# Moving the query and context bf16 splitting for all tiles ahead of the main attention pipeline, with per-tile part buffers, new store semaphores and spread-out weight loads

A Trainium2 kernel in raw Bass, reviewed for correctness before it was run.

## The reference

~~~python
import numpy as np
import jax
import jax.numpy as jnp
def _softmax(x, axis=-1):
    return jax.nn.softmax(x, axis=axis)
def _gelu(x):
    return jax.nn.gelu(x, approximate=True)
def _silu(x):
    return jax.nn.silu(x)
def _sigmoid(x):
    return jax.nn.sigmoid(x)
def _layernorm(x, axis=-1, eps=1e-05):
    m = jnp.mean(x, axis=axis, keepdims=True)
    v = jnp.var(x, axis=axis, keepdims=True)
    return (x - m) / jnp.sqrt(v + eps)
def _scatter_add(tgt, idx, src, axis=0):
    return tgt.at[idx].add(src)
def _segment_sum(src, seg, n):
    return jax.ops.segment_sum(src, seg, n)
kernel_name = 'mk_xattn_ffn_d1_seqx_r8_8a0d96'
def setup_inputs(seed: int=0):
    np.random.seed(seed)
    _w = jnp.asarray
    def _rec_inputs():
        import jax
        import jax.numpy as jnp
        _rk = jax.random.key(seed)
        x = 7.22e-05 + 1 * jax.random.normal(jax.random.fold_in(_rk, 1), (16, 64, 256), jnp.float32)
        _lenS = 64 - jax.random.randint(jax.random.fold_in(_rk, 7), (16,), 0, max(1, 64 // 4) + 1, jnp.int32)
        _lenS2 = 64 - jax.random.randint(jax.random.fold_in(_rk, 8), (16,), 0, max(1, 64 // 4) + 1, jnp.int32)
        _ctx_2048P = jax.random.normal(jax.random.fold_in(_rk, 11), (16, 16, 256), jnp.float32)
        _ctx_2048c = jax.random.dirichlet(jax.random.fold_in(_rk, 511), 0.3 * jnp.ones((16,), jnp.float32), (16, 64))
        _ctx_2048t = jnp.einsum('bsk,bkd->bsd', _ctx_2048c, _ctx_2048P)
        _ctx_2048t = _ctx_2048t * jax.lax.rsqrt(jnp.mean(jnp.square(_ctx_2048t)) + 1e-12) * 0.953939
        ctx_2048 = 4.13588e-05 + 0.999923 * (_ctx_2048t + 0.3 * jax.random.normal(jax.random.fold_in(_rk, 611), (16, 64, 256), jnp.float32))
        return (x, ctx_2048)
    x, ctx_2048 = _rec_inputs()
    def _L0_xattn_setup():
        import jax, jax.numpy as jnp
        import numpy as np
        N_HEAD = 8
        key = jax.random.key(seed)
        k1, k2, k3 = jax.random.split(key, 3)
        B, D, L = (4, 128, 256)
        q = jax.random.normal(k1, (B, D, L), dtype=jnp.float32)
        k = jax.random.normal(k2, (B, D, L), dtype=jnp.float32)
        v = jax.random.normal(k3, (B, D, L), dtype=jnp.float32)
        gamma = jnp.ones((), dtype=jnp.float32)
        return {'q': q, 'k': k, 'v': v, 'gamma': gamma}
    _L0_xattn_all = _L0_xattn_setup()
    _L0_xattn_in = {k: v for k, v in _L0_xattn_all.items() if k in ('gamma',)}
    del _L0_xattn_all
    def _L0_ffn_setup():
        import jax, jax.numpy as jnp
        import numpy as np
        EPS = 1e-05
        RMS_EPS = 1e-06
        def activation_quant(x, num_bits=8):
            qn = -2 ** (num_bits - 1)
            qp = 2 ** (num_bits - 1) - 1
            xf = x.astype(jnp.float32)
            s = qp / jnp.clip(jnp.max(jnp.abs(xf), axis=-1, keepdims=True), EPS, None)
            return (jnp.clip(jnp.round(xf * s), qn, qp) / s).astype(x.dtype)
        def weight_quant(w):
            wf = w.astype(jnp.float32)
            s = 1.0 / jnp.clip(jnp.mean(jnp.abs(wf)), EPS, None)
            return (jnp.clip(jnp.round(wf * s), -1.0, 1.0) / s).astype(w.dtype)
        def bit_linear(x, w):
            qx = x + jax.lax.stop_gradient(activation_quant(x) - x)
            qw = w + jax.lax.stop_gradient(weight_quant(w) - w)
            return jnp.einsum('bsh,oh->bso', qx, qw)
        def rms_norm(x, weight, eps=RMS_EPS):
            xf = x.astype(jnp.float32)
            var = jnp.mean(xf * xf, axis=-1, keepdims=True)
            return weight * (xf * jax.lax.rsqrt(var + eps)).astype(x.dtype)
        key = jax.random.key(seed)
        k1, k2, k3, k4 = jax.random.split(key, 4)
        B, S, H, I = (2, 256, 256, 1024)
        scale = 1.0 / np.sqrt(H)
        return {'x': jax.random.normal(k1, (B, S, H), dtype=jnp.float32), 'w_gate': jax.random.normal(k2, (I, H), dtype=jnp.float32) * scale, 'w_up': jax.random.normal(k3, (I, H), dtype=jnp.float32) * scale, 'w_down': jax.random.normal(k4, (H, I), dtype=jnp.float32) * (1.0 / np.sqrt(I)), 'ln_weight': jnp.ones((I,), dtype=jnp.float32)}
    _L0_ffn_all = _L0_ffn_setup()
    _L0_ffn_in = {k: v for k, v in _L0_ffn_all.items() if k in ('w_gate', 'w_up', 'w_down', 'ln_weight')}
    del _L0_ffn_all
    return {'x': x, 'ctx_2048': ctx_2048, 'L0_xattn_gamma': _L0_xattn_in['gamma'], 'L0_ffn_w_gate': _L0_ffn_in['w_gate'], 'L0_ffn_w_up': _L0_ffn_in['w_up'], 'L0_ffn_w_down': _L0_ffn_in['w_down'], 'L0_ffn_ln_weight': _L0_ffn_in['ln_weight']}
def reference(x, ctx_2048, L0_xattn_gamma, L0_ffn_w_gate, L0_ffn_w_up, L0_ffn_w_down, L0_ffn_ln_weight):
    import jax
    import jax.numpy as jnp
    def _L0_xattn_ref(q, k, v, gamma):
        import jax, jax.numpy as jnp
        import numpy as np
        N_HEAD = 8
        B, Dq, Lq = q.shape
        Dv, Lk = (v.shape[-2], v.shape[-1])
        h = N_HEAD
        dq = Dq // h
        dv = Dv // h
        qh = q.reshape(B, h, dq, Lq)
        kh = k.reshape(B, h, dq, Lk)
        vh = v.reshape(B, h, dv, Lk)
        scale = 1.0 / jnp.sqrt(jnp.asarray(dq, dtype=q.dtype))
        qk = jnp.einsum('bhdq,bhdl->bhql', qh, kh) * scale
        sm = jax.nn.softmax(qk, axis=-1)
        ret = jnp.einsum('bhql,bhdl->bhdq', sm, vh)
        ret = ret.reshape(B, Dv, Lq)
        return gamma * ret
    def _L0_ffn_ref(x, w_gate, w_up, w_down, ln_weight):
        import jax, jax.numpy as jnp
        import numpy as np
        EPS = 1e-05
        RMS_EPS = 1e-06
        def activation_quant(x, num_bits=8):
            qn = -2 ** (num_bits - 1)
            qp = 2 ** (num_bits - 1) - 1
            xf = x.astype(jnp.float32)
            s = qp / jnp.clip(jnp.max(jnp.abs(xf), axis=-1, keepdims=True), EPS, None)
            return (jnp.clip(jnp.round(xf * s), qn, qp) / s).astype(x.dtype)
        def weight_quant(w):
            wf = w.astype(jnp.float32)
            s = 1.0 / jnp.clip(jnp.mean(jnp.abs(wf)), EPS, None)
            return (jnp.clip(jnp.round(wf * s), -1.0, 1.0) / s).astype(w.dtype)
        def bit_linear(x, w):
            qx = x + jax.lax.stop_gradient(activation_quant(x) - x)
            qw = w + jax.lax.stop_gradient(weight_quant(w) - w)
            return jnp.einsum('bsh,oh->bso', qx, qw)
        def rms_norm(x, weight, eps=RMS_EPS):
            xf = x.astype(jnp.float32)
            var = jnp.mean(xf * xf, axis=-1, keepdims=True)
            return weight * (xf * jax.lax.rsqrt(var + eps)).astype(x.dtype)
        h = jax.nn.silu(bit_linear(x, w_gate)) * bit_linear(x, w_up)
        h = rms_norm(h, ln_weight)
        return bit_linear(h, w_down)
    x = x + _L0_xattn_ref(_layernorm(x, axis=-1), ctx_2048, ctx_2048, L0_xattn_gamma)
    x = x + _L0_ffn_ref(_layernorm(x, axis=-1), L0_ffn_w_gate, L0_ffn_w_up, L0_ffn_w_down, L0_ffn_ln_weight)
    return x
_drawn_inputs = setup_inputs
def setup_inputs(seed=0):
    import zlib
    import numpy as np
    out = dict(_drawn_inputs(seed))
    spreads = {'L0_ffn_ln_weight': (1.0, 0.2)}
    factors = {}
    for name, (base, spread) in spreads.items():
        noise = np.random.default_rng([zlib.crc32(name.encode()), seed]).standard_normal(out[name].shape)
        drawn = base * np.exp(spread * noise) if base else spread * noise
        out[name] = jnp.asarray(drawn.astype(out[name].dtype))
    for name, factor in factors.items():
        out[name] = (out[name] * factor).astype(out[name].dtype)
    return out
~~~

## The kernel before

This version passed the check below.

Parts that the change does not touch are left out, as marked.

~~~python
from contextlib import ExitStack
import concourse.bass as bass
from concourse import mybir
ALU = mybir.AluOpType
ACT = mybir.ActivationFunctionType
AX = mybir.AxisListType
F32 = mybir.dt.float32
BF16 = mybir.dt.bfloat16
P = 128
B, D, L = 16, 64, 256
HEADS = 8
DH = D // HEADS
ROWS = B * D
T = ROWS // P
BH = P // DH
HALF = BH // 2
HID = 1024
PARTS = 3
REP = DH * PARTS
STACK = REP * PARTS
STACK_M = STACK + PARTS
A_BANKS = 3
MBUF = 4
QT, LT, KC = L // P, L // P, L // P
IC = HID // P
NBUF = 3
LAG = 14
RING = 8
GROUP = 4
SCALE = float(DH) ** -0.5
EPS = 1e-5
RMS_EPS = 1e-6
QP = 127.0
ROUND = 12582912.0
N_W = float(HID * L)
DMA = 16
PE_CTX, PE_M, PE_OTR, PE_RET, PE_ATR = 15, 21, 64, 70, 82
PE_G0, PE_G1, PE_HTR0, PE_HTR1, PE_DOWN = 86, 88, 105, 108, 113
ACT_QK1, ACT_QK2, ACT_CTX, ACT_M, ACT_O, ACT_AQ, ACT_AT = -43, -37, 16, 20, 62, 79, 82
ACT_T0, ACT_T1, ACT_SQ, ACT_HQ, ACT_H0, ACT_H1 = 86, 87, 93, 101, 107, 108
DVE_DEN, DVE_NORM, DVE_X1, DVE_LN, DVE_AGGR, DVE_XN, DVE_AMAX = 64, 66, 69, 69, 70, 73, 73
DVE_GU0, DVE_H0, DVE_GU1, DVE_H1, DVE_HMAX, DVE_OUT = 88, 88, 89, 90, 95, 113
POOL_XHAT, POOL_QK1, POOL_QK3, POOL_M, POOL_RSTD = -41, -38, -33, 21, 71
POOL_A, POOL_HW0, POOL_HW1, POOL_CR, POOL_H = 77, 97, 100, 100, 101
SP_STORE, SP_LOAD, SP_OUT = -38, -27, 119
ACT_WS, WS_STEP, PE_W, DVE_W, POOL_WQ, DVE_WQ, WQ_STEP = 40, 4, 51, 51, 52, 54, 5
PE_WB, WB_STEP, WB_LAG = 56, 2, 0
BANK_CTX, BANK_M, BANK_OTR, BANK_RET, BANK_ATR, BANK_HTR0, BANK_HTR1, BANK_DOWN, BANK_W = 1, 1, 0, 0, 1, 0, 1, 0, 0
FIRST = -BH
PV_LAG = 2
PERIOD = 2 * BH
LAST = (PERIOD * (T - 1) + SP_OUT) // 2 + 2
N = BH * T
def tile_at(m, r):
    u, rest = divmod(m - r, PERIOD)
    return u if rest == 0 and 0 <= u < T else None
def half_at(m, r):
    k, rest = divmod(m - r, PERIOD // 2)
    return k if rest == 0 and 0 <= k < 2 * T else None
def unit(n):
    t, i = divmod(n, BH)
    return t, i, HALF * (i // HALF) + 2 * (i % GROUP) + (i % HALF) // GROUP
def build(nc, x, ctx_in, gamma, w_gate, w_up, w_down, ln_weight, out):
    q_scratch = nc.dram_tensor("q_scratch", (T, DH, PARTS, BH, L), BF16, kind="Internal").ap()
    k_scratch = nc.dram_tensor("k_scratch", (T, DH, PARTS, BH, L), BF16, kind="Internal").ap()
    x_rows = x.rearrange("(g b) d l -> g (b d) l", g=T)
    ctx_rows = ctx_in.rearrange("(g b) d l -> g (b d) l", g=T)
    out_rows = out.rearrange("(g b) d l -> g (b d) l", g=T)
    with ExitStack() as ctx:
        def sb(name, shape, dt=F32):
            return ctx.enter_context(nc.sbuf_tensor(name, shape, dt))
        def ps(name):
            return ctx.enter_context(nc.psum_tensor(name, [P, 512], F32))
        def sem(name):
            return ctx.enter_context(nc.semaphore(name))
        x_sb = sb("x_sb", [P, T, L])
        c_sb = sb("c_sb", [P, T, L])
        w_sb = sb("w_sb", [P, 3, HID * L // P])
        lnw = sb("lnw", [P, HID])
        gam = sb("gam", [P, 1])
        ident = sb("ident", [P, P])
        ident_b = sb("ident_b", [P, P], BF16)
        ones = sb("ones", [P, P])
        neg_half = sb("neg_half", [P, T])
        minus_one = sb("minus_one", [P, 1])
        stats = sb("stats", [P, T, 6])
        mv = sb("mv", [P, T, 2])
        rstd = sb("rstd", [P, T])
        shift = sb("shift", [P, T - 1])
        xhat = sb("xhat", [P, 2, L])
        rest = sb("rest", [P, 2, L])
        q_parts = sb("q_parts", [P, 2, PARTS, L], BF16)
        k_parts = sb("k_parts", [P, 2, PARTS, L], BF16)
        q_stack = sb("q_stack", [STACK_M, NBUF, BH, L], BF16)
        k_stack = sb("k_stack", [STACK_M, NBUF, BH, L], BF16)
        one_rows = sb("one_rows", [PARTS, L], BF16)
        mneg = sb("mneg", [P, MBUF, HALF * QT])
        mrest = sb("mrest", [P, HALF * QT])
        m_parts = sb("m_parts", [P, 2, PARTS, HALF * QT], BF16)
        mt = sb("mt", [PARTS * HALF * QT, 2, P], BF16)
        probs = sb("probs", [P, RING, LT * L])
        vt = sb("vt", [P, 2, LT, BH // 2, 2, 4 * DH])
        o_sb = sb("o_sb", [P, 2 * L])
        rden = sb("rden", [P, 2, QT, HALF])
        on = sb("on", [P, QT, 2, HALF, DH])
        x1 = sb("x1", [P, 2, L])
        stats2 = sb("stats2", [P, 6])
        mv2 = sb("mv2", [P, 2])
# ... lines 109 to 149 left out
        s_x = [sem(f"x_loaded{i}") for i in range(2)]
        s_c = [sem(f"ctx_loaded{i}") for i in range(3)]
        s_w = [sem(f"w_loaded{i}") for i in range(3)]
        s_lnw = sem("lnw_loaded")
        s_rows = sem("rows_of_ones_made")
        s_ident = sem("ident_made")
        s_const = sem("const_made")
        s_vt0 = sem("vt_cleared")
        s_xvar = sem("x_variance")
        s_rstd = sem("x_rstd")
        s_xhat = sem("xhat_made")
        s_p1 = sem("first_part")
        s_r1 = sem("first_rest")
        s_p2 = sem("second_part")
        s_p3 = sem("third_part")
        s_qst = [sem(f"q_stored{i}") for i in range(2)]
        s_kst = [[sem(f"k_part{c}_stored{i}") for i in range(2)] for c in range(PARTS)]
        s_ones = [sem(f"ones_loaded{i}") for i in range(NBUF)]
        s_stack = [sem(f"stack_loaded{i}") for i in range(NBUF)]
        s_first = sem("first_stack_half_loaded")
        s_a = sem("a_scores")
        s_red = sem("row_max")
        s_ms = sem("max_split")
        s_mt = sem("max_transposed")
        s_mtsb = sem("max_rows_copied")
        s_mrow = [sem(f"max_rows_loaded{i}") for i in range(2)]
        s_b = sem("b_scores")
        s_exp = sem("exps")
        s_pv = sem("outputs_summed")
        s_ctr = sem("ctx_transposed")
        s_vt = sem("vt_ready")
        s_oev = sem("o_copied")
# ... lines 182 to 215 left out
        s_ws = sem("w_abs_sums")
        s_wt = sem("w_totals")
        s_wm = sem("w_means")
        s_wr = sem("w_rounded")
        s_wq = sem("w_limited")
        s_wtr = sem("w_transposed")
        s_wT = sem("wT_act")
        s_wTd = sem("wT_dve")
        s_dve = sem("dve_chain")
        s_pool = sem("pool_chain")
        block = ctx.enter_context(nc.Block())
        def gate_up(u, c):
            return (psA[0], psA[1]) if (u, c) == (T - 1, 1) else (psG, psU)
        WB = {PE_WB + WB_STEP * k: k for k in range(12)}
        def store(eng, t, k, c):
            src, dst, done = ((k_parts, k_scratch, s_kst[c]), (q_parts, q_scratch, s_qst))[k]
            eng.dma_start(dst[t, :, c].rearrange("d b l -> b d l"), src[:, t % 2, c, :]).then_inc(done[t % 2], DMA)
        def first_rest(eng, t, k):
            eng.wait_ge(s_p1, 2 * t + k + 1)
            eng.tensor_tensor(rest[:, k, :], (c_sb[:, t, :], xhat[:, t % 2, :])[k], (k_parts, q_parts)[k][:, t % 2, 0, :],
                              ALU.subtract).then_inc(s_r1, 1)
        def third_part(eng, t, k):
            if t >= 2:
                eng.wait_ge((s_kst[2], s_qst)[k][t % 2], (DMA, PARTS * DMA)[k] * (t // 2))
            eng.wait_ge(s_p2, 2 * t + k + 1)
            part = (k_parts, q_parts)[k]
            eng.tensor_tensor(part[:, t % 2, 2, :], rest[:, k, :], part[:, t % 2, 1, :], ALU.subtract).then_inc(s_p3, 1)
        def weigh(eng, u, c):
            eng.wait_ge(s_h, 2 * u + c + 1)
            if u:
                eng.wait_ge(s_hq, u)
            else:
                eng.wait_ge(s_lnw, 2 * DMA)
            half = slice(c * 512, (c + 1) * 512)
            eng.tensor_tensor(hw[:, half], h[:, half], lnw[:, half], ALU.mult).then_inc(s_hw, 1)
        def load_k(eng, t, units, done):
            for c in range(PARTS):
                eng.wait_ge(s_kst[c][t % 2], DMA * (t // 2 + 1))
                row = k_scratch[t, :, c, units].rearrange("d b l -> d (b l)")
                eng.dma_start(k_stack[REP * c:REP * (c + 1), t % NBUF, units].rearrange("p b l -> p (b l)"),
                              row.unsqueeze(1).to_broadcast([DH, PARTS, row.shape[1]])).then_inc(done, DMA)
        def load_q(eng, t, units, done):
            eng.wait_ge(s_qst[t % 2], PARTS * DMA * (t // 2 + 1))
            rows = q_scratch[t, :, :, units].rearrange("d c b l -> (d c) (b l)")
            for c in range(PARTS):
                eng.dma_start(q_stack[REP * c:REP * (c + 1), t % NBUF, units].rearrange("p b l -> p (b l)"),
                              rows).then_inc(done, DMA)
        def load_ones(eng, t):
            eng.dma_start(k_stack[STACK:STACK_M, t],
                          one_rows[:, :].unsqueeze(1).to_broadcast([PARTS, BH, L])).then_inc(s_ones[t], DMA)
        @block.sync
        def _(sp):
            sp.dma_start(c_sb[:, 0, :], ctx_rows[0]).then_inc(s_c[0], DMA)
            sp.dma_start(x_sb[:, 0, :], x_rows[0]).then_inc(s_x[0], DMA)
            sp.dma_start(c_sb[:, 1, :], ctx_rows[1]).then_inc(s_c[1], DMA)
            sp.dma_start(x_sb[:, 1:T, :], x_rows[1:T].rearrange("g p l -> p g l")).then_inc(s_x[1], DMA)
            for c in range(PARTS):
                sp.wait_ge((s_p1, s_p2, s_p3)[c], 2)
                store(sp, 0, 1, c)
            load_q(sp, 0, slice(0, HALF), s_first)
            load_k(sp, 0, slice(HALF, BH), s_stack[0])
            load_q(sp, 0, slice(HALF, BH), s_stack[0])
            sp.wait_ge(s_rows, 1)
            load_ones(sp, 0)
            for m in range(2 * FIRST, 2 * LAST):
                t = tile_at(m, SP_STORE)
                if t:
                    for c in range(PARTS):
                        for k in range(2):
                            sp.wait_ge((s_p1, s_p2, s_p3)[c], 2 * t + k + 1)
                            store(sp, t, k, c)
                t = tile_at(m, SP_LOAD)
                if t:
                    if t >= NBUF:
                        sp.wait_ge(s_b, BH * (t - NBUF + 1))
                    load_k(sp, t, slice(0, BH), s_stack[t % NBUF])
                    load_q(sp, t, slice(0, BH), s_stack[t % NBUF])
                    if t < NBUF:
                        load_ones(sp, t)
                k = half_at(m, ACT_M)
                if k is not None:
                    t, half = divmod(k, 2)
                    sp.wait_ge(s_mtsb, k + 1)
                    sp.dma_start(q_stack[STACK:STACK_M, t % NBUF, half * HALF:(half + 1) * HALF, :]
                                 .rearrange("c b (q l) -> c (b q) l", q=QT), mt[:, k % 2, :]).then_inc(s_mrow[half], DMA)
                u = tile_at(m, SP_OUT)
                if u is not None:
                    sp.wait_ge(s_out, u + 1)
                    sp.dma_start(out_rows[u], y_sb[:, u % 2, :]).then_inc(s_st[u % 2], DMA)
            for i in range(2):
                sp.wait_ge(s_st[i], DMA * (T // 2))
        @block.tensor
        def _(pe):
            read = {}
            def take(bank, reader, count):
                if bank in read:
                    pe.wait_ge(*read[bank])
                read[bank] = (reader, count)
            def keep_clock(count):
                for _ in range(count):
                    pe.matmul(psB[0][:, :], aT[:, 0, :], wgT[:, 0, 0, 0:512], start=True, stop=True)
            pe.wait_ge(s_ident, 2)
            for m in range(2 * FIRST, 2 * LAST):
                n, after = divmod(m, 2)
                if not after and 0 <= n < N:
                    t, i, bh = unit(n)
                    if n == 0:
                        pe.wait_ge(s_first, 2 * PARTS * DMA)
                    if n == HALF or (t and i == 0):
                        pe.wait_ge(s_stack[t % NBUF], 2 * PARTS * DMA * (t // NBUF + 1))
                    if n >= A_BANKS:
                        pe.wait_ge(s_red, n - A_BANKS + 1)
                    for qt in range(QT):
                        mm = pe.matmul(psA[n % A_BANKS][:, qt * L:(qt + 1) * L],
                                       q_stack[0:STACK, t % NBUF, bh, qt * P:(qt + 1) * P],
                                       k_stack[0:STACK, t % NBUF, bh, :], start=True, stop=True)
                    mm.then_inc(s_a, 1)
                b = n - LAG
                if after and 0 <= b < N:
                    t, i, bh = unit(b)
                    if i % HALF == 0:
                        pe.wait_ge(s_mrow[i // HALF], DMA * (t + 1))
                    if b < NBUF * BH and i == 0:
                        pe.wait_ge(s_ones[t], DMA)
                    if b >= 2:
                        pe.wait_ge(s_exp, b - 1)
                    for lt in range(LT):
                        mm = pe.matmul(psB[b % 2][:, lt * L:(lt + 1) * L],
                                       k_stack[:, t % NBUF, bh, lt * P:(lt + 1) * P],
                                       q_stack[:, t % NBUF, bh, :], start=True, stop=True)
                    mm.then_inc(s_b, 1)
                g = (n - LAG - PV_LAG) // GROUP
                if after and (n - LAG - PV_LAG) % GROUP == GROUP - 1 and 0 <= g < N // GROUP:
                    t, i = divmod(g, BH // GROUP)
                    half, par = divmod(i, 2)
                    pe.wait_ge(s_exp, GROUP * (g + 1))
                    if i == 0:
# ... lines 353 to 355 left out
                    for lt in range(LT):
                        for j in range(GROUP):
                            mm = pe.matmul(psO[32 * j:32 * (j + 1), half * L:(half + 1) * L],
                                           vt[:, t % 2, lt, half * GROUP + j, par, :],
                                           probs[:, (GROUP * g + j) % RING, lt * L:(lt + 1) * L],
                                           start=(par == 0 and lt == 0), stop=(par == 1 and lt == LT - 1))
                    mm.then_inc(s_pv, 1)
                t = tile_at(m, PE_CTX)
                if t is not None:
                    take(BANK_CTX, s_vt, 2 * (t + 1))
                    pe.wait_ge(s_c[min(t, 2)], DMA)
                    for lt in range(LT):
                        mm = pe.transpose(banks[BANK_CTX][:, lt * P:(lt + 1) * P], c_sb[:, t, lt * P:(lt + 1) * P], ident[:, :])
                    mm.then_inc(s_ctr, 1)
                k = half_at(m, PE_M)
                if k is not None:
                    take(BANK_M, s_mtsb, k + 1)
                    pe.wait_ge(s_ms, k + 1)
                    pe.transpose(banks[BANK_M][0:PARTS * HALF * QT, 0:P // 2].bitcast(BF16),
                                 m_parts[:, k % 2].rearrange("p c n -> p (c n)"), ident_b[:, :]).then_inc(s_mt, 1)
                if m == PE_W:
# ... lines 377 to 379 left out
                if m in WB:
                    k = WB[m]
                    bank = banks[k % 2]
                    take(k % 2, (s_wT, s_wTd)[k % 2], k // 2 + 1)
                    w, r = divmod(k, 4)
                    pe.wait_ge(s_wq, w + 1)
                    for j in range(4):
                        if w < 2:
                            cc, kc = divmod(r, 2)
                            src = w_sb[:, w, (4 * cc + j) * L + kc * P:(4 * cc + j) * L + (kc + 1) * P]
                        else:
                            ic, hc = 2 * r + j // 2, j % 2
                            src = w_sb[:, w, hc * HID + ic * P:hc * HID + (ic + 1) * P]
                        mm = pe.transpose(bank[:, j * P:(j + 1) * P], src, ident[:, :])
                    mm.then_inc(s_wtr, 1)
                u = tile_at(m, PE_OTR)
# ... lines 396 to 416 left out
                for c, r in ((0, PE_G0), (1, PE_G1)):
                    u = tile_at(m, r)
                    if u is not None:
# ... lines 420 to 423 left out
                        if (u, c) == (T - 1, 1):
                            pe.wait_ge(s_red, N)
                        for w, bank, done, reader in ((0, gate_up(u, c)[0], s_g, s_gu), (1, gate_up(u, c)[1], s_u, s_h)):
                            if (u, c) != (T - 1, 1):
                                take(w, reader, 2 * u + c + 1)
                            for kc in range(KC):
                                mm = pe.matmul(bank[:, :], aT[:, kc, :], wgT[:, w, kc, c * 512:(c + 1) * 512],
                                               start=(kc == 0), stop=(kc == KC - 1))
                            mm.then_inc(done, 1)
                        if (u, c) == (T - 1, 1):
                            keep_clock(4)
# ... lines 435 to 440 left out
                for c, r in ((0, PE_HTR0), (1, PE_HTR1)):
                    u = tile_at(m, r)
                    if u is not None:
                        last = (u, c) == (T - 1, 0)
                        pe.wait_ge(*((s_hq, u + 1) if not last else (s_hq_last, 1)))
                        bank = banks[(BANK_HTR0, BANK_HTR1)[c]]
                        take((BANK_HTR0, BANK_HTR1)[c], *((s_hT, min(2 * u + c + 1, 2 * T - 1)) if not last else (s_hT_last, 1)))
                        for j in range(4):
                            ic = 4 * c + j
# ... lines 450 to 452 left out
                if u is not None:
                    take(BANK_DOWN, s_out, u + 1)
                    for ic in range(IC):
                        if ic == 0 and u == T - 1:
                            pe.wait_ge(s_hT_last, 1)
                        elif ic % (IC // 2) == 0:
                            pe.wait_ge(s_hT, min(2 * u + ic // 4 + 1, 2 * T - 1))
                        mm = pe.matmul(banks[BANK_DOWN][:, 0:L], hT[:, ic, :], wdT[:, ic, :], start=(ic == 0), stop=(ic == IC - 1))
                    mm.then_inc(s_y, 1)
        @block.scalar
        def _(act):
            act.wait_ge(s_c[0], DMA)
            act.activation(k_parts[:, 0, 0, :], c_sb[:, 0, :], ACT.Copy).then_inc(s_p1, 1)
            act.wait_ge(s_p1, 1)
            store(act, 0, 0, 0)
            act.wait_ge(s_r1, 1)
            act.activation(k_parts[:, 0, 1, :], rest[:, 0, :], ACT.Copy).then_inc(s_p2, 1)
            act.wait_ge(s_p2, 1)
            store(act, 0, 0, 1)
            act.wait_ge(s_xhat, 1)
            act.activation(q_parts[:, 0, 0, :], xhat[:, 0, :], ACT.Copy).then_inc(s_p1, 1)
            act.wait_ge(s_p3, 1)
            store(act, 0, 0, 2)
            act.wait_ge(s_r1, 2)
            act.activation(q_parts[:, 0, 1, :], rest[:, 1, :], ACT.Copy).then_inc(s_p2, 1)
            act.wait_ge(s_p3, 2)
            load_k(act, 0, slice(0, HALF), s_first)
            for m in range(2 * FIRST, 2 * LAST):
                n, after = divmod(m, 2)
                b = n - LAG
                if after and 0 <= b < N:
                    act.wait_ge(s_b, b + 1)
                    if b >= RING:
                        act.wait_ge(s_pv, (b - RING) // GROUP + 1)
                    act.activation(probs[:, b % RING, :], psB[b % 2][:, :], ACT.Exp, scale=SCALE).then_inc(s_exp, 1)
                t = tile_at(m, ACT_QK1)
                if t:
                    if t >= 2:
                        act.wait_ge(s_kst[0][t % 2], DMA * (t // 2))
                        act.wait_ge(s_qst[t % 2], PARTS * DMA * (t // 2))
                    act.wait_ge(s_c[min(t, 2)], DMA)
                    act.activation(k_parts[:, t % 2, 0, :], c_sb[:, t, :], ACT.Copy).then_inc(s_p1, 1)
                    act.wait_ge(s_xhat, t + 1)
                    act.activation(q_parts[:, t % 2, 0, :], xhat[:, t % 2, :], ACT.Copy).then_inc(s_p1, 1)
                t = tile_at(m, ACT_QK2)
                if t:
                    if t >= 2:
                        act.wait_ge(s_kst[1][t % 2], DMA * (t // 2))
                    for k in range(2):
                        act.wait_ge(s_r1, 2 * t + k + 1)
                        act.activation((k_parts, q_parts)[k][:, t % 2, 1, :], rest[:, k, :], ACT.Copy).then_inc(s_p2, 1)
                    if t == 1:
                        act.dma_start(c_sb[:, 2:T, :], ctx_rows[2:T].rearrange("g p l -> p g l")).then_inc(s_c[2], DMA)
                        for k, w in enumerate((w_gate, w_up, w_down)):
                            act.dma_start(w_sb[:, k, :].rearrange("p (c n) -> p c n", c=w.shape[0] // P),
                                          w.rearrange("(c p) n -> p c n", p=P)).then_inc(s_w[k], DMA)
                        act.dma_start(lnw[:, :], ln_weight.partition_broadcast(P)).then_inc(s_lnw, DMA)
                        act.dma_start(gam[:, :], gamma.partition_broadcast(P)).then_inc(s_lnw, DMA)
                k, off = divmod(m - ACT_WS, WS_STEP)
                if off == 0 and 0 <= k < 3:
                    act.wait_ge(s_w[k], DMA)
                    act.activation(unused[:, :], w_sb[:, k, :], ACT.Abs,
                                   accum_out=wsum[:, k:k + 1]).then_inc(s_ws, 1)
                    act.wait_ge(s_ws, k + 1)
                k = half_at(m, ACT_M)
                if k is not None:
                    act.wait_ge(s_mt, k + 1)
                    if k >= 2:
                        act.wait_ge(s_mrow[k % 2], DMA * (k // 2))
                    act.activation(mt[:, k % 2, :], banks[BANK_M][0:PARTS * HALF * QT, 0:P // 2].bitcast(BF16),
                                   ACT.Copy).then_inc(s_mtsb, 1)
                u = tile_at(m, ACT_O)
                if u is not None:
                    act.wait_ge(s_pv, (BH // GROUP) * (u + 1))
                    if u:
                        act.wait_ge(s_otr, u)
                    act.activation(o_sb[:, :], psO[:, :], ACT.Copy).then_inc(s_oev, 1)
                if m - WB_LAG in WB and WB[m - WB_LAG] % 2 == 0:
                    k = WB[m - WB_LAG]
                    act.wait_ge(s_wtr, k + 1)
                    w, r = divmod(k, 4)
                    cc, kc = divmod(r, 2)
                    dst = wgT[:, w, kc, 512 * cc:512 * (cc + 1)] if w < 2 else wdT[:, 2 * r:2 * r + 2, :].rearrange("p a b -> p (a b)")
                    act.activation(dst, psG[:, :], ACT.Identity, bias=-ROUND).then_inc(s_wT, 1)
                u = tile_at(m, ACT_AQ)
                if u is not None:
                    act.wait_ge(s_asig, u + 1)
                    if u:
                        act.wait_ge(s_atr, u)
                    act.activation(aq[:, :], xn[:, :], ACT.Identity, bias=ROUND, scale=a_sig[:, 0:1]).then_inc(s_aq, 1)
                u = tile_at(m, ACT_AT)
                if u is not None:
                    act.wait_ge(s_atr, u + 1)
# ... lines 546 to 558 left out
                if u is not None:
                    if u:
                        act.wait_ge(s_cr, u)
                    if u < T - 1:
                        act.wait_ge(s_h, 2 * u + 2)
                        act.activation(unused[:, 0:HID], h[:, :], ACT.Square, accum_out=ssq[:, 0:1]).then_inc(s_ssq, 1)
                    else:
                        for c in range(2):
                            act.wait_ge(s_h, 2 * u + c + 1)
# ... lines 568 to 570 left out
                if u is not None:
                    act.wait_ge(s_hsig, u + 1)
                    if u:
                        act.wait_ge(s_htr, 2 * u)
                    first = 0 if u < T - 1 else HID // 2
                    act.activation(hq[:, first:HID], hw[:, first:HID], ACT.Identity, bias=ROUND,
                                   scale=h_sig[:, 0:1]).then_inc(s_hq, 1)
                for c, r, bank in ((0, ACT_H0, banks[BANK_HTR0]), (1, ACT_H1, banks[BANK_HTR1])):
                    u = tile_at(m, r)
                    if u is not None and (u, c) != (T - 1, 0):
                        act.wait_ge(s_htr, 2 * u + c + 1)
                        if u:
                            act.wait_ge(s_y, u)
                        act.activation(hT[:, 4 * c:4 * c + 4, :].rearrange("p a b -> p (a b)"), bank[:, :],
                                       ACT.Identity, bias=-ROUND).then_inc(s_hT, 1)
                t = tile_at(m, ACT_CTX)
                if t is not None:
                    act.wait_ge(s_ctr, t + 1)
                    act.wait_ge(s_vt0, 4)
                    if t >= 2:
                        act.wait_ge(s_pv, (BH // GROUP) * (t - 1))
                    src = banks[BANK_CTX][:, 0:LT * P].rearrange("p (a b i d) -> p a b i d", a=LT, i=2, d=DH)
                    for i in range(2):
                        act.activation(vt[:, t % 2, :, :, i, 2 * DH * i:2 * DH * i + DH], src[:, :, :, i, :],
                                       ACT.Copy).then_inc(s_vt, 1)
        @block.vector
        def _(dve):
            links = [0]
            def link(ins):
                links[0] += 1
                ins.then_inc(s_dve, 1)
# ... lines 602 to 604 left out
            dve.bn_aggr(mv[:, 0, :], stats[:, 0, :]).then_inc(s_xvar, 1)
            first_rest(dve, 0, 0)
            dve.wait_ge(s_rstd, 1)
            dve.tensor_scalar(xhat[:, 0, :], x_sb[:, 0, :], mv[:, 0, 0:1], rstd[:, 0:1],
                              ALU.subtract, ALU.mult).then_inc(s_xhat, 1)
            third_part(dve, 0, 0)
            dve.wait_ge(s_xhat, 1)
            first_rest(dve, 0, 1)
            third_part(dve, 0, 1)
            for m in range(2 * FIRST, 2 * LAST):
                n, after = divmod(m, 2)
                if m == 2 * FIRST:
                    dve.wait_ge(s_x[1], DMA)
# ... lines 618 to 622 left out
                    st.then_inc(s_xvar, 1)
                if after and 0 <= n < N:
                    k = n // HALF
                    if n % HALF == 0 and k >= MBUF:
# ... lines 627 to 642 left out
                if m - WB_LAG in WB and WB[m - WB_LAG] % 2 == 1:
# ... lines 644 to 647 left out
                    dve.wait_ge(s_wtr, k + 1)
                    dve.tensor_scalar(dst, psU[:, :], ROUND, None, ALU.subtract).then_inc(s_wTd, 1)
                u = tile_at(m, DVE_DEN)
                if u is not None:
                    dve.wait_ge(s_otr, u + 1)
                    o = banks[BANK_OTR][:, :].rearrange("p (a q b d) -> p a q b d", a=2, q=QT, d=2 * DH)
                    if u:
                        dve.wait_ge(s_on, 2 * u)
                    dve.reciprocal(rden[:, :, :, :], o[:, :, :, :, DH]).then_inc(s_den, 1)
                u = tile_at(m, DVE_NORM)
                if u is not None:
# ... lines 659 to 686 left out
                if u is not None:
                    dve.wait_ge(s_rstd2, u + 1)
                    if u:
                        dve.wait_ge(s_aq, u)
                    dve.tensor_scalar(xn[:, :], x1[:, u % 2, :], mv2[:, 0:1], rstd2[:, 0:1], ALU.subtract,
                                      ALU.mult).then_inc(s_xn, 1)
                u = tile_at(m, DVE_AMAX)
# ... lines 694 to 721 left out
                if u is not None:
# ... lines 723 to 728 left out
                    if u == T - 1:
# ... lines 730 to 743 left out
                        dve.tensor_scalar(hT[:, 0:IC // 2, :].rearrange("p a b -> p (a b)"), banks[BANK_HTR0][:, :],
                                          ROUND, None, ALU.subtract).then_inc(s_hT_last, 1)
                u = tile_at(m, DVE_OUT)
                if u is not None:
# ... lines 748 to 754 left out
        def _(pool):
            links = [0]
            def link(ins):
                links[0] += 1
                ins.then_inc(s_pool, 1)
# ... lines 760 to 769 left out
            pool.wait_ge(s_const, 3)
            pool.wait_ge(s_xvar, 1)
            link(pool.tensor_scalar(rstd[:, 0:1], mv[:, 0, 1:2], 1.0, EPS, ALU.mult, ALU.add))
            pool.tensor_tensor(rstd[:, 0:1], rstd[:, 0:1], neg_half[:, 0:1], ALU.pow).then_inc(s_rstd, 1)
            pool.wait_ge(s_xvar, 2)
            link(pool.tensor_scalar(rstd[:, 1:T], mv[:, 1:T, 1], 1.0, EPS, ALU.mult, ALU.add))
            link(pool.tensor_tensor(rstd[:, 1:T], rstd[:, 1:T], neg_half[:, 1:T], ALU.pow))
            link(pool.tensor_tensor(shift[:, :], mv[:, 1:T, 0], rstd[:, 1:T], ALU.mult))
            link(pool.tensor_scalar(shift[:, :], shift[:, :], -1.0, 0.0, ALU.mult, ALU.add))
            link(pool.memset(vt[:, :, :, :, :, :], 0.0))
            for i in range(2):
                for b in range(2):
                    pool.memset(vt[:, b, :, :, i, 2 * DH * i + DH:2 * DH * i + DH + 1], 1.0).then_inc(s_vt0, 1)
            for m in range(2 * FIRST, 2 * LAST):
                n, after = divmod(m, 2)
                t = tile_at(m, POOL_XHAT)
                if t:
                    if t >= 2:
                        pool.wait_ge(s_p1, 2 * t - 2)
                    pool.tensor_scalar(xhat[:, t % 2, :], x_sb[:, t, :], rstd[:, t:t + 1], shift[:, t - 1:t],
                                       ALU.mult, ALU.add).then_inc(s_xhat, 1)
                    pool.wait_ge(s_xhat, t + 1)
                t = tile_at(m, POOL_QK1)
                if t:
                    for k in range(2):
                        if t == 1:
                            pool.wait_ge(s_p3, k + 1)
                        first_rest(pool, t, k)
                t = tile_at(m, POOL_QK3)
                if t:
                    for k in range(2):
                        third_part(pool, t, k)
                k, off = divmod(m - POOL_WQ, WQ_STEP)
                if off == 0 and 0 <= k < 3:
                    if k == 0:
                        pool.wait_ge(s_wm, 1)
                    pool.tensor_scalar(w_sb[:, k, :], w_sb[:, k, :], winv[:, k:k + 1], ROUND, ALU.mult,
                                       ALU.add).then_inc(s_wr, 1)
                k = half_at(m, POOL_M)
                if k is not None:
                    pool.wait_ge(s_red, HALF * (k + 1))
                    if k >= 2:
                        pool.wait_ge(s_mt, k - 1)
                    worst, part = mneg[:, k % MBUF, :], m_parts[:, k % 2]
                    link(pool.tensor_copy(part[:, 0, :], worst))
                    link(pool.tensor_tensor(mrest[:, :], worst, part[:, 0, :], ALU.subtract))
                    link(pool.tensor_copy(part[:, 1, :], mrest[:, :]))
                    pool.tensor_tensor(part[:, 2, :], mrest[:, :], part[:, 1, :], ALU.subtract).then_inc(s_ms, 1)
                u = tile_at(m, POOL_RSTD)
                if u is not None:
                    pool.wait_ge(s_var2, u + 1)
# ... lines 821 to 823 left out
                if u is not None:
                    if u < T - 1:
                        pool.wait_ge(s_amax, u + 1)
                        link(pool.tensor_scalar(a_inv[:, :], a_max[:, :], EPS, 1.0 / QP, ALU.max, ALU.mult))
                        if u:
                            pool.wait_ge(s_aq, u)
                        else:
                            pool.wait_ge(s_wm, 1)
                        pool.tensor_tensor(a_sig[:, :], a_inv[:, :], minus_one[:, 0:1], ALU.pow).then_inc(s_asig, 1)
                    else:
                        pool.wait_ge(s_asig, T)
                    if u:
# ... lines 836 to 843 left out
                for c, r in ((0, POOL_HW0), (1, POOL_HW1)):
                    u = tile_at(m, r)
                    if u is not None and 2 * u + c < 2 * T - 1:
                        weigh(pool, u, c)
                u = tile_at(m, POOL_CR)
# ... lines 849 to 857 left out
                u = tile_at(m, POOL_H)
                if u is not None and u < T - 1:
                    pool.wait_ge(s_hmax, u + 1)
                    pool.wait_ge(s_cr, u + 1)
# ... lines 862 to 868 left out
_INS = ["x", "ctx_2048", "L0_xattn_gamma", "L0_ffn_w_gate", "L0_ffn_w_up", "L0_ffn_w_down", "L0_ffn_ln_weight"]
def kernel(**inputs):
# ... lines 871 to 876 left out
    for name in _INS:
        a = _np.ascontiguousarray(inputs[name])
        arrays[f"in_{name}_dram"] = a
        args.append(nc.dram_tensor(f"in_{name}_dram", a.shape, _mybir.dt.from_np(a.dtype), kind="ExternalInput").ap())
    args.append(nc.dram_tensor("out_0_dram", (B, D, L), F32, kind="ExternalOutput").ap())
    build(nc, *args)
    r = _run(nc, [arrays], core_ids=[0])
    return r.results[0]["out_0_dram"]
~~~

## The change

The change takes the three-way bf16 split of the normalised queries and the context off the 32-step tile period and runs it on its own 8-step schedule, so all tiles are split, and stored to scratch, early in the run. `q_parts` and `k_parts` get one slot per tile, which removes the waits on earlier stores, and `rest` becomes double-buffered so neighbouring tiles can overlap. The store semaphores of tiles 1 to 7 become one per tile, waited on once before that tile's stack load. The context load moves to the ScalarE prelude, and the three weight loads are spread over steps -2, 24 and 30.

~~~diff
--- before.py
+++ after.py
@@ -35,15 +35,18 @@
 N_W = float(HID * L)
 DMA = 16
 PE_CTX, PE_M, PE_OTR, PE_RET, PE_ATR = 15, 21, 64, 70, 82
 PE_G0, PE_G1, PE_HTR0, PE_HTR1, PE_DOWN = 86, 88, 105, 108, 113
-ACT_QK1, ACT_QK2, ACT_CTX, ACT_M, ACT_O, ACT_AQ, ACT_AT = -43, -37, 16, 20, 62, 79, 82
+ACT_CTX, ACT_M, ACT_O, ACT_AQ, ACT_AT = 16, 20, 62, 79, 82
 ACT_T0, ACT_T1, ACT_SQ, ACT_HQ, ACT_H0, ACT_H1 = 86, 87, 93, 101, 107, 108
 DVE_DEN, DVE_NORM, DVE_X1, DVE_LN, DVE_AGGR, DVE_XN, DVE_AMAX = 64, 66, 69, 69, 70, 73, 73
 DVE_GU0, DVE_H0, DVE_GU1, DVE_H1, DVE_HMAX, DVE_OUT = 88, 88, 89, 90, 95, 113
-POOL_XHAT, POOL_QK1, POOL_QK3, POOL_M, POOL_RSTD = -41, -38, -33, 21, 71
+POOL_M, POOL_RSTD = 21, 71
 POOL_A, POOL_HW0, POOL_HW1, POOL_CR, POOL_H = 77, 97, 100, 100, 101
-SP_STORE, SP_LOAD, SP_OUT = -38, -27, 119
+SP_LOAD, SP_OUT = -27, 119
+QK_BASE, QK_STEP = -12, 8
+POOL_XHAT, ACT_QK1, POOL_QK1, ACT_QK2, POOL_QK3, SP_STORE = 0, 1, 8, 9, 16, 17
+ACT_W = (-2, 24, 30)
 ACT_WS, WS_STEP, PE_W, DVE_W, POOL_WQ, DVE_WQ, WQ_STEP = 40, 4, 51, 51, 52, 54, 5
 PE_WB, WB_STEP, WB_LAG = 56, 2, 0
 BANK_CTX, BANK_M, BANK_OTR, BANK_RET, BANK_ATR, BANK_HTR0, BANK_HTR1, BANK_DOWN, BANK_W = 1, 1, 0, 0, 1, 0, 1, 0, 0
 FIRST = -BH
@@ -53,8 +56,11 @@
 N = BH * T
 def tile_at(m, r):
     u, rest = divmod(m - r, PERIOD)
     return u if rest == 0 and 0 <= u < T else None
+def split_at(m, r):
+    u, rest = divmod(m - r - QK_BASE, QK_STEP)
+    return u + 1 if rest == 0 and 0 <= u < T - 1 else None
 def half_at(m, r):
     k, rest = divmod(m - r, PERIOD // 2)
     return k if rest == 0 and 0 <= k < 2 * T else None
 def unit(n):
@@ -87,11 +93,11 @@
         mv = sb("mv", [P, T, 2])
         rstd = sb("rstd", [P, T])
         shift = sb("shift", [P, T - 1])
         xhat = sb("xhat", [P, 2, L])
-        rest = sb("rest", [P, 2, L])
-        q_parts = sb("q_parts", [P, 2, PARTS, L], BF16)
-        k_parts = sb("k_parts", [P, 2, PARTS, L], BF16)
+        rest = sb("rest", [P, 2, 2, L])
+        q_parts = sb("q_parts", [P, T, PARTS, L], BF16)
+        k_parts = sb("k_parts", [P, T, PARTS, L], BF16)
         q_stack = sb("q_stack", [STACK_M, NBUF, BH, L], BF16)
         k_stack = sb("k_stack", [STACK_M, NBUF, BH, L], BF16)
         one_rows = sb("one_rows", [PARTS, L], BF16)
         mneg = sb("mneg", [P, MBUF, HALF * QT])
@@ -161,10 +167,11 @@
         s_p1 = sem("first_part")
         s_r1 = sem("first_rest")
         s_p2 = sem("second_part")
         s_p3 = sem("third_part")
-        s_qst = [sem(f"q_stored{i}") for i in range(2)]
-        s_kst = [[sem(f"k_part{c}_stored{i}") for i in range(2)] for c in range(PARTS)]
+        s_kst0 = [sem(f"k_part{c}_stored") for c in range(PARTS)]
+        s_qst0 = sem("q_stored")
+        s_parts = [sem(f"parts_stored{t}") for t in range(1, T)]
         s_ones = [sem(f"ones_loaded{i}") for i in range(NBUF)]
         s_stack = [sem(f"stack_loaded{i}") for i in range(NBUF)]
         s_first = sem("first_stack_half_loaded")
         s_a = sem("a_scores")
@@ -227,40 +234,35 @@
         def gate_up(u, c):
             return (psA[0], psA[1]) if (u, c) == (T - 1, 1) else (psG, psU)
         WB = {PE_WB + WB_STEP * k: k for k in range(12)}
         def store(eng, t, k, c):
-            src, dst, done = ((k_parts, k_scratch, s_kst[c]), (q_parts, q_scratch, s_qst))[k]
-            eng.dma_start(dst[t, :, c].rearrange("d b l -> b d l"), src[:, t % 2, c, :]).then_inc(done[t % 2], DMA)
+            src, dst = ((k_parts, k_scratch), (q_parts, q_scratch))[k]
+            done = s_parts[t - 1] if t else (s_kst0[c], s_qst0)[k]
+            eng.dma_start(dst[t, :, c].rearrange("d b l -> b d l"), src[:, t, c, :]).then_inc(done, DMA)
         def first_rest(eng, t, k):
             eng.wait_ge(s_p1, 2 * t + k + 1)
-            eng.tensor_tensor(rest[:, k, :], (c_sb[:, t, :], xhat[:, t % 2, :])[k], (k_parts, q_parts)[k][:, t % 2, 0, :],
-                              ALU.subtract).then_inc(s_r1, 1)
+            eng.tensor_tensor(rest[:, t % 2, k, :], (c_sb[:, t, :], xhat[:, t % 2, :])[k],
+                              (k_parts, q_parts)[k][:, t, 0, :], ALU.subtract).then_inc(s_r1, 1)
         def third_part(eng, t, k):
-            if t >= 2:
-                eng.wait_ge((s_kst[2], s_qst)[k][t % 2], (DMA, PARTS * DMA)[k] * (t // 2))
             eng.wait_ge(s_p2, 2 * t + k + 1)
             part = (k_parts, q_parts)[k]
-            eng.tensor_tensor(part[:, t % 2, 2, :], rest[:, k, :], part[:, t % 2, 1, :], ALU.subtract).then_inc(s_p3, 1)
+            eng.tensor_tensor(part[:, t, 2, :], rest[:, t % 2, k, :], part[:, t, 1, :], ALU.subtract).then_inc(s_p3, 1)
         def weigh(eng, u, c):
             eng.wait_ge(s_h, 2 * u + c + 1)
             if u:
                 eng.wait_ge(s_hq, u)
             else:
                 eng.wait_ge(s_lnw, 2 * DMA)
             half = slice(c * 512, (c + 1) * 512)
             eng.tensor_tensor(hw[:, half], h[:, half], lnw[:, half], ALU.mult).then_inc(s_hw, 1)
-        def load_k(eng, t, units, done):
-            for c in range(PARTS):
-                eng.wait_ge(s_kst[c][t % 2], DMA * (t // 2 + 1))
-                row = k_scratch[t, :, c, units].rearrange("d b l -> d (b l)")
-                eng.dma_start(k_stack[REP * c:REP * (c + 1), t % NBUF, units].rearrange("p b l -> p (b l)"),
-                              row.unsqueeze(1).to_broadcast([DH, PARTS, row.shape[1]])).then_inc(done, DMA)
-        def load_q(eng, t, units, done):
-            eng.wait_ge(s_qst[t % 2], PARTS * DMA * (t // 2 + 1))
+        def load_k(eng, t, c, units, done):
+            row = k_scratch[t, :, c, units].rearrange("d b l -> d (b l)")
+            eng.dma_start(k_stack[REP * c:REP * (c + 1), t % NBUF, units].rearrange("p b l -> p (b l)"),
+                          row.unsqueeze(1).to_broadcast([DH, PARTS, row.shape[1]])).then_inc(done, DMA)
+        def load_q(eng, t, c, units, done):
             rows = q_scratch[t, :, :, units].rearrange("d c b l -> (d c) (b l)")
-            for c in range(PARTS):
-                eng.dma_start(q_stack[REP * c:REP * (c + 1), t % NBUF, units].rearrange("p b l -> p (b l)"),
-                              rows).then_inc(done, DMA)
+            eng.dma_start(q_stack[REP * c:REP * (c + 1), t % NBUF, units].rearrange("p b l -> p (b l)"),
+                          rows).then_inc(done, DMA)
         def load_ones(eng, t):
             eng.dma_start(k_stack[STACK:STACK_M, t],
                           one_rows[:, :].unsqueeze(1).to_broadcast([PARTS, BH, L])).then_inc(s_ones[t], DMA)
         @block.sync
@@ -271,26 +273,34 @@
             sp.dma_start(x_sb[:, 1:T, :], x_rows[1:T].rearrange("g p l -> p g l")).then_inc(s_x[1], DMA)
             for c in range(PARTS):
                 sp.wait_ge((s_p1, s_p2, s_p3)[c], 2)
                 store(sp, 0, 1, c)
-            load_q(sp, 0, slice(0, HALF), s_first)
-            load_k(sp, 0, slice(HALF, BH), s_stack[0])
-            load_q(sp, 0, slice(HALF, BH), s_stack[0])
+            sp.wait_ge(s_qst0, PARTS * DMA)
+            for c in range(PARTS):
+                load_q(sp, 0, c, slice(0, HALF), s_first)
+            for c in range(PARTS):
+                sp.wait_ge(s_kst0[c], DMA)
+                load_k(sp, 0, c, slice(HALF, BH), s_stack[0])
+            for c in range(PARTS):
+                load_q(sp, 0, c, slice(HALF, BH), s_stack[0])
             sp.wait_ge(s_rows, 1)
             load_ones(sp, 0)
             for m in range(2 * FIRST, 2 * LAST):
-                t = tile_at(m, SP_STORE)
-                if t:
+                t = split_at(m, SP_STORE)
+                if t is not None:
                     for c in range(PARTS):
                         for k in range(2):
                             sp.wait_ge((s_p1, s_p2, s_p3)[c], 2 * t + k + 1)
                             store(sp, t, k, c)
                 t = tile_at(m, SP_LOAD)
                 if t:
                     if t >= NBUF:
                         sp.wait_ge(s_b, BH * (t - NBUF + 1))
-                    load_k(sp, t, slice(0, BH), s_stack[t % NBUF])
-                    load_q(sp, t, slice(0, BH), s_stack[t % NBUF])
+                    sp.wait_ge(s_parts[t - 1], 2 * PARTS * DMA)
+                    for c in range(PARTS):
+                        load_k(sp, t, c, slice(0, BH), s_stack[t % NBUF])
+                    for c in range(PARTS):
+                        load_q(sp, t, c, slice(0, BH), s_stack[t % NBUF])
                     if t < NBUF:
                         load_ones(sp, t)
                 k = half_at(m, ACT_M)
                 if k is not None:
@@ -465,48 +475,47 @@
             act.activation(k_parts[:, 0, 0, :], c_sb[:, 0, :], ACT.Copy).then_inc(s_p1, 1)
             act.wait_ge(s_p1, 1)
             store(act, 0, 0, 0)
             act.wait_ge(s_r1, 1)
-            act.activation(k_parts[:, 0, 1, :], rest[:, 0, :], ACT.Copy).then_inc(s_p2, 1)
+            act.activation(k_parts[:, 0, 1, :], rest[:, 0, 0, :], ACT.Copy).then_inc(s_p2, 1)
             act.wait_ge(s_p2, 1)
             store(act, 0, 0, 1)
             act.wait_ge(s_xhat, 1)
             act.activation(q_parts[:, 0, 0, :], xhat[:, 0, :], ACT.Copy).then_inc(s_p1, 1)
             act.wait_ge(s_p3, 1)
             store(act, 0, 0, 2)
             act.wait_ge(s_r1, 2)
-            act.activation(q_parts[:, 0, 1, :], rest[:, 1, :], ACT.Copy).then_inc(s_p2, 1)
+            act.activation(q_parts[:, 0, 1, :], rest[:, 0, 1, :], ACT.Copy).then_inc(s_p2, 1)
             act.wait_ge(s_p3, 2)
-            load_k(act, 0, slice(0, HALF), s_first)
+            for c in range(PARTS):
+                act.wait_ge(s_kst0[c], DMA)
+                load_k(act, 0, c, slice(0, HALF), s_first)
+            act.dma_start(c_sb[:, 2:T, :], ctx_rows[2:T].rearrange("g p l -> p g l")).then_inc(s_c[2], DMA)
             for m in range(2 * FIRST, 2 * LAST):
                 n, after = divmod(m, 2)
                 b = n - LAG
                 if after and 0 <= b < N:
                     act.wait_ge(s_b, b + 1)
                     if b >= RING:
                         act.wait_ge(s_pv, (b - RING) // GROUP + 1)
                     act.activation(probs[:, b % RING, :], psB[b % 2][:, :], ACT.Exp, scale=SCALE).then_inc(s_exp, 1)
-                t = tile_at(m, ACT_QK1)
-                if t:
-                    if t >= 2:
-                        act.wait_ge(s_kst[0][t % 2], DMA * (t // 2))
-                        act.wait_ge(s_qst[t % 2], PARTS * DMA * (t // 2))
+                t = split_at(m, ACT_QK1)
+                if t is not None:
                     act.wait_ge(s_c[min(t, 2)], DMA)
-                    act.activation(k_parts[:, t % 2, 0, :], c_sb[:, t, :], ACT.Copy).then_inc(s_p1, 1)
+                    act.activation(k_parts[:, t, 0, :], c_sb[:, t, :], ACT.Copy).then_inc(s_p1, 1)
                     act.wait_ge(s_xhat, t + 1)
-                    act.activation(q_parts[:, t % 2, 0, :], xhat[:, t % 2, :], ACT.Copy).then_inc(s_p1, 1)
-                t = tile_at(m, ACT_QK2)
-                if t:
-                    if t >= 2:
-                        act.wait_ge(s_kst[1][t % 2], DMA * (t // 2))
+                    act.activation(q_parts[:, t, 0, :], xhat[:, t % 2, :], ACT.Copy).then_inc(s_p1, 1)
+                t = split_at(m, ACT_QK2)
+                if t is not None:
                     for k in range(2):
                         act.wait_ge(s_r1, 2 * t + k + 1)
-                        act.activation((k_parts, q_parts)[k][:, t % 2, 1, :], rest[:, k, :], ACT.Copy).then_inc(s_p2, 1)
-                    if t == 1:
-                        act.dma_start(c_sb[:, 2:T, :], ctx_rows[2:T].rearrange("g p l -> p g l")).then_inc(s_c[2], DMA)
-                        for k, w in enumerate((w_gate, w_up, w_down)):
-                            act.dma_start(w_sb[:, k, :].rearrange("p (c n) -> p c n", c=w.shape[0] // P),
-                                          w.rearrange("(c p) n -> p c n", p=P)).then_inc(s_w[k], DMA)
+                        act.activation((k_parts, q_parts)[k][:, t, 1, :], rest[:, t % 2, k, :], ACT.Copy).then_inc(s_p2, 1)
+                if m in ACT_W:
+                    k = ACT_W.index(m)
+                    w = (w_gate, w_up, w_down)[k]
+                    act.dma_start(w_sb[:, k, :].rearrange("p (c n) -> p c n", c=w.shape[0] // P),
+                                  w.rearrange("(c p) n -> p c n", p=P)).then_inc(s_w[k], DMA)
+                    if k == 2:
                         act.dma_start(lnw[:, :], ln_weight.partition_broadcast(P)).then_inc(s_lnw, DMA)
                         act.dma_start(gam[:, :], gamma.partition_broadcast(P)).then_inc(s_lnw, DMA)
                 k, off = divmod(m - ACT_WS, WS_STEP)
                 if off == 0 and 0 <= k < 3:
@@ -781,25 +790,26 @@
                 for b in range(2):
                     pool.memset(vt[:, b, :, :, i, 2 * DH * i + DH:2 * DH * i + DH + 1], 1.0).then_inc(s_vt0, 1)
             for m in range(2 * FIRST, 2 * LAST):
                 n, after = divmod(m, 2)
-                t = tile_at(m, POOL_XHAT)
-                if t:
+                t = split_at(m, POOL_XHAT)
+                if t is not None:
                     if t >= 2:
                         pool.wait_ge(s_p1, 2 * t - 2)
+                        pool.wait_ge(s_r1, 2 * t - 2)
                     pool.tensor_scalar(xhat[:, t % 2, :], x_sb[:, t, :], rstd[:, t:t + 1], shift[:, t - 1:t],
                                        ALU.mult, ALU.add).then_inc(s_xhat, 1)
                     pool.wait_ge(s_xhat, t + 1)
-                t = tile_at(m, POOL_QK1)
-                if t:
-                    for k in range(2):
-                        if t == 1:
-                            pool.wait_ge(s_p3, k + 1)
-                        first_rest(pool, t, k)
-                t = tile_at(m, POOL_QK3)
-                if t:
+                t = split_at(m, POOL_QK3)
+                if t is not None:
                     for k in range(2):
                         third_part(pool, t, k)
+                t = split_at(m, POOL_QK1)
+                if t is not None:
+                    for k in range(2):
+                        if t >= 2:
+                            pool.wait_ge(s_p3, 2 * t + k - 3)
+                        first_rest(pool, t, k)
                 k, off = divmod(m - POOL_WQ, WQ_STEP)
                 if off == 0 and 0 <= k < 3:
                     if k == 0:
                         pool.wait_ge(s_wm, 1)
~~~

## The check

The check is the build for the chip, then a run in the instruction-level simulator with its race detector on. The run must end, and the outputs must be finite and agree with the reference within bounds. The ways it can end:

A. it passes
B. a data race: two accesses to the same memory (SBUF, PSUM or DRAM) that nothing orders, a PSUM bank conflict among them
C. a semaphore race: a wait that different increments can meet, or an increment or clear that is not ordered with a wait and can change what the wait sees
D. deadlock or hang: instructions wait on each other for ever, whether the build finds the cycle, the simulator stops, or the run times out
E. NaN or inf turns up in an output or on the way
F. wrong values: finite, but they differ from the reference by more than the check allows
G. a read of memory that was never written or still holds another tile's data, or an access out of bounds
H. the build refuses the kernel: no space, an operand or instruction that the hardware rules do not allow, or a check of the builder such as low-precision accumulation
I. the chip stops the program with an error

## The review, before the run

Constants: T = 8, PERIOD = 32, and m runs from -32 to 345. `split_at` gives t = 1..7 at m = -12 + r + 8(t-1). Pool XHAT is therefore at -12..36, Act QK1 at -11..37, Pool QK1 at -4..44, Act QK2 at -3..45, Pool QK3 at 4..52 and SP store at 5..53. All lie within the loop, and each tile appears once.

**xhat (2 slots).** Pool rewrites slot t%2 after `pool.wait_ge(s_p1, 2 * t - 2)` and `pool.wait_ge(s_r1, 2 * t - 2)`. These cover the Act copy and the `first_rest` reads of tile t-2. At t = 2 the second wait covers DVE's read of tile 0. Safe.

**rest (2 slots).** Pool's `first_rest` for t >= 2 waits `s_p3 >= 2t + k - 3`, which is `third_part(t-2, k)`. That step had itself waited on `s_p2`, so Act's read is also finished. At t = 1 the slot is fresh, so dropping the old t == 1 wait is sound.

**q_parts, k_parts.** There is one slot per tile and no reuse, so the removed store waits guarded nothing that remains. Each store waits for its own part count, `2 * t + k + 1`.

**Semaphores with two producers.** `s_r1`, `s_p3` and `s_xhat` are raised by DVE for tile 0 and by Pool afterwards.
- Pool's tile 1 `first_rest` needs `s_p1 >= 3`, which Act raises only after its prelude wait `s_r1 >= 2`.
- Pool's tile 1 `third_part` needs `s_p2 >= 3`, raised after Act's `s_p3 >= 2`.
- Pool's first `s_xhat` follows `s_xvar >= 2`, which DVE raises after its own tile 0 `xhat`.

No early wait can be met by the wrong increment.

**DMA counts.**
- `s_parts[t-1]` gets 6 × 16 = 96, and the wait is `2 * PARTS * DMA` = 96.
- `s_qst0` gets 48 and is waited at 48. Each `s_kst0[c]` gets 16 and is waited at 16, on both SP and Act.
- `s_first` gets 3 q loads from SP and 3 k loads from Act, 96 in all.
- `s_stack` gets 96 per use, as before.

Every scratch read follows a full count.

**Deadlock.**
- At step s, Pool runs XHAT(t+1), QK3(t-1), QK1(t), and needs Act only up to s-7. Act at s+1 needs XHAT(t+1) and QK1(t) from Pool at s.
- Act's step-20 wait on `s_mt` reaches PE 21 and Pool 21. Pool 20 needs Act 13. No cycle.
- At step 36 Pool needs Act 29, whose exp(0) needs PE B(0) and the max rows sent by SP at 20. SP reaches 20 after store(2), which needs Pool 12.
- Pool 52 runs QK3(7) before the wait on `s_wm`. SP's store(7) at 53 follows.
- SP at 5 stores tile 1 before it waits for that tile's 96.

**Loads.** `c_sb[:, 2:T]` is issued in Act's prelude, before QK1(2) waits on `s_c[2]`. Weights are issued at -2, 24 and 30 and first read at 40, 44 and 48 behind `s_w[k]`. `lnw` and `gam` still raise `s_lnw` twice.

**Shapes and numerics.** Every index of `rest`, `q_parts` and `k_parts` carries the new dimension, and the arithmetic is unchanged.

**Space, the least trusted place.** The parts grow from 3,072 to 12,288 bytes per partition each, and `rest` grows from 2,048 to 4,096, so 20,480 bytes are added. The visible tensors sum to about 158,000 bytes. The unseen ones (`wgT`, `wdT`, `h`, `hw`, `hq`, `hT`, `unused` and others) come to about 47,600 if the integer-valued matmul operands are bf16, giving about 205,600. The Trainium skill's SBUF page leaves about 208 KiB (212,992) after the descriptor scratch. That fits with a few KiB to spare. If those operands were all fp32 it would overflow, but small integers exact in bf16 make that unlikely.

Chances: A 72%, B 6%, C 4%, D 4%, E 1%, F 2%, G 1%, H 9%, I 1%.

Forecast: A

## The result

The version passed the check.

## An earlier try

An earlier version of this change failed with a data race:

~~~text
RaceCondition: Single-core race (core 0)
WRITE(xhat) without proper synchronization with prior op READ(xhat) which is Pool instruction #27, but this WRITE is only synchronized with Pool instructions through #25.
Prior Instruction I-3455 :  PL TensorTensor wait:S[first_part]>=4 out=[dt.float32@rest_set+768:[[1024, 128], [1, 256]]] in=[dt.float32@xhat_set+256:[[512, 128], [1, 256]], dt.bfloat16@q_parts_set+768:[[6144, 128], [1, 256]]] op=AluOpType.subtract  update:S[first_rest]++1
Current Instruction I-3457 :  PL TensorScalarPtr wait:S[first_part]>=4 out=[dt.float32@xhat_set+256:[[512, 128], [1, 256]]] in=[dt.float32@x_sb_set+768:[[2048, 128], [1, 256]], dt.float32@rstd_set+3:[[8, 128], [1, 1]], dt.float32@shift_set+2:[[7, 128], [1, 1]]] op0=AluOpType.mult reverse0=False op1=AluOpType.add reverse1=False apply_transpose=False is_tensor_scalar_addr=False is_scalar_tensor_tensor=False is_tensor_tensor_scan=False negate_second_output=False  update:S[xhat_made]++1
~~~

From that version to this one:

~~~diff
--- before.py
+++ after.py
@@ -789,30 +789,31 @@
             for i in range(2):
                 for b in range(2):
                     pool.memset(vt[:, b, :, :, i, 2 * DH * i + DH:2 * DH * i + DH + 1], 1.0).then_inc(s_vt0, 1)
             for m in range(2 * FIRST, 2 * LAST):
                 n, after = divmod(m, 2)
                 t = split_at(m, POOL_XHAT)
                 if t is not None:
                     if t >= 2:
                         pool.wait_ge(s_p1, 2 * t - 2)
+                        pool.wait_ge(s_r1, 2 * t - 2)
                     pool.tensor_scalar(xhat[:, t % 2, :], x_sb[:, t, :], rstd[:, t:t + 1], shift[:, t - 1:t],
                                        ALU.mult, ALU.add).then_inc(s_xhat, 1)
                     pool.wait_ge(s_xhat, t + 1)
                 t = split_at(m, POOL_QK3)
                 if t is not None:
                     for k in range(2):
                         third_part(pool, t, k)
                 t = split_at(m, POOL_QK1)
                 if t is not None:
                     for k in range(2):
-                        if t == 1:
-                            pool.wait_ge(s_p3, k + 1)
+                        if t >= 2:
+                            pool.wait_ge(s_p3, 2 * t + k - 3)
                         first_rest(pool, t, k)
                 k, off = divmod(m - POOL_WQ, WQ_STEP)
                 if off == 0 and 0 <= k < 3:
                     if k == 0:
                         pool.wait_ge(s_wm, 1)
                     pool.tensor_scalar(w_sb[:, k, :], w_sb[:, k, :], winv[:, k:k + 1], ROUND, ALU.mult,
                                        ALU.add).then_inc(s_wr, 1)
                 k = half_at(m, POOL_M)
                 if k is not None:
~~~

## Which parts matter

Each of these was run through the same check:

- the change without its part at lines 469 to 479 (from `act.activation(k_parts[:, 0, 1, :], rest[:, 0, :], ACT.Copy).then_inc(`) of the kernel before: was refused by the build ("AssertionError: activation free size mismatch: AP[0] has 256 elements per partition, AP[1] has 512 elements per partition /   line 889, in kernel: build(nc, *args) /   line 472, in build: @block.scalar")

## Why

The schedule decides the riskiest place. `split_at` with `QK_BASE` = -12 and `QK_STEP` = 8 puts XHAT(t) at step 8t-20. QK3(t-2) and QK1(t-1) fall in the same step. Pool's code runs them in the order XHAT, QK3, QK1.

**xhat.** Slot t%2 is rewritten by XHAT(t). For t ≥ 3 its last Pool reader is `first_rest(t-2, 1)`, eight steps earlier on the same engine.

In the kernel before, QK3(t-2) came well before XHAT(t). Its wait on `s_p2` is met only after ScalarE waited on `s_r1` for that tile, so Pool had indirect proof that the read was finished. In the new schedule XHAT(t) stands ahead of QK3(t-2), and that proof arrives too late. `pool.wait_ge(s_p1, 2 * t - 2)` proves that ScalarE's copy of tile t-2 is done, and says nothing of the `first_rest` reads of that tile.

The earlier try failed exactly there. The write has `x_sb_set+768`, so t = 3 and slot 1. The read has `q_parts_set+768` and `rest_set+768`, so t = 1 and k = 1. Both wait for `S[first_part]>=4`. In code order the Pool work is XHAT(2), `first_rest(1, 0)`, `first_rest(1, 1)`, XHAT(3). The message's "synchronized with Pool instructions through #25" fits XHAT(2), which Pool itself waits for with `pool.wait_ge(s_xhat, t + 1)`.

The added line `pool.wait_ge(s_r1, 2 * t - 2)` closes it. When XHAT(t) is reached, `first_rest` has been issued for tiles 0 to t-2, which is 2(t-1) increments. The wait therefore needs every one of them, and no later increment can stand in. At t = 2 it also covers DVE's read for tile 0. It cannot hang, because all its producers come earlier.

**rest.** `first_rest(t, k)` overwrites what `third_part(t-2, k)` reads. That read raises `s_p3` as increment 2(t-2)+k+1 = 2t+k-3, which is the number in `pool.wait_ge(s_p3, 2 * t + k - 3)`. ScalarE's read of the same slot precedes it through `eng.wait_ge(s_p2, 2 * t + k + 1)`. Moving QK3 in front of QK1 is already in the earlier try.

**q_parts, k_parts.** One slot per tile means no slot is written twice, so the removed store waits have nothing left to protect.

**Scratch and stacks.** Tile t ≥ 1 has six stores on `s_parts[t - 1]`, 96 in all. `sp.wait_ge(s_parts[t - 1], 2 * PARTS * DMA)` asks for all 96. For tile 1 both fall at step 5, with the stores first in SP's code. A smaller count could let a load start before some part has landed; this was not run.

**Shapes.** The run that kept the old prelude indexing of `rest` was refused by the build: "AP[0] has 256 elements per partition, AP[1] has 512 elements per partition". The extra index in `rest[:, 0, 0, :]` and `rest[:, 0, 1, :]` is required by the new shape.

**Space.** The parts and `rest` grow by 20,480 bytes per partition. The build accepted that.

What is not settled: the step from the earlier try changed two waits together, and its report is of a race on `xhat`. No run left out the `s_p3` wait alone, nor restored the t == 1 wait. Whether the detector would next have reported `rest` is not run.

## On a chip

No chip run is shown, and neither is a timing. For the scratch traffic, the Trainium skill's page "DMA: Bandwidth & Descriptors" says that only the full count means the data has landed, and the code waits for the whole 96. Whether the unordered Pool write of the earlier try would have damaged `xhat` on silicon is shown by nothing here: the skill's "GPSIMD Engine Reference" warns of one core reading what another wrote, which is not this case.

## The review in hindsight

The forecast was right. The deciding step was under xhat, where the review named both the Act copy and the `first_rest` reads of tile t-2 and took the two waits together to cover them. The second of those waits, on `s_r1`, is missing from the earlier try.

The review was thin on why that wait is needed. Under Deadlock it lists XHAT(t+1), QK3(t-1) and QK1(t) in one step, with XHAT first, but it does not say that this removes the older indirect order through `s_p2`. It also did not count that exactly 2t-2 increments of `s_r1` can have been issued by then.

It named space as the least trusted place and gave a data race 6%. The failed earlier try shows that `xhat` reuse was a delicate place. The space estimate had to lean on guessed dtypes for tensors in omitted lines; the build settles that the kernel fits.

## What to carry to other kernels

When a schedule is tightened, list for every reused buffer the last reader on each engine, the writer's own engine included, and find the wait that proves each read finished. An order that used to come indirectly through another engine's semaphore can vanish when two stages land in the same step in a new code order. The simulator's race detector did not accept Pool program order alone between a read and a later overwrite. Check the wait by counting how many increments can have been issued when it is reached.
